# Rotary attention with quantised branch, then thresholded attention and channel mixing

A Trainium2 kernel in raw Bass, and a series of changes to it. Each change is traced through the code, then its result is given.

The kernel keeps all eight batches in `x_sb` and runs in two phases. First four engines software-pipeline 64 head pairs of causal rotary attention: the tensor engine multiplies split high and low halves, the vector engine adds biases and takes maxima, the scalar engine computes exponentials, and Pool rotates and normalises. After each batch's eight pairs a `tail` adds the quantised product and the output projection into `x_sb`. A second loop over batches then does layernorm, a thresholded attention and a gated channel mix, reusing the same PSUM banks. Counting semaphores, incremented by the producing instructions and compared with thresholds computed from the pair or batch index, order the engines.

## The inputs

The reference program's inputs, by name, type and shape:

~~~text
L0_attn_x: float32 [8, 512, 256]
L0_attn_Wq: float32 [256, 1024]
L0_attn_bq: float32 [1024]
L0_attn_Wk: float32 [256, 1024]
L0_attn_bk: float32 [1024]
L0_attn_Wv: float32 [256, 1024]
L0_attn_bv: float32 [1024]
L0_attn_Wo: float32 [1024, 256]
L0_attn_bo: float32 [256]
L0_ffn_weight_int8: int8 [256, 256]
L0_ffn_weight_scale: float32 [256, 1]
L0_ffn_bias: float32 [256]
L1_attn_compare_left: float32 [256, 64]
L1_attn_compare_right: float32 [256, 64]
L1_attn_threshold: float32 [1]
L1_attn_gate_bias: float32 [1]
L1_ffn_W_r: float32 [256, 256]
L1_ffn_W_k: float32 [256, 256]
L1_ffn_W_v: float32 [256, 256]
L1_ffn_mu_r: float32 [256]
L1_ffn_mu_k: float32 [256]
~~~

## The kernel

This version passes the check below. Parts that the changes do not touch are left out, as marked.

~~~python
import concourse.bass as bass
from concourse import mybir
from contextlib import ExitStack
NB = 8
SQ = 512
D = 256
H = 16
L = 64
P = 128
NT = SQ // P
KT = D // P
NP = H // 2
EPS = 1e-5
MAGIC = 1.5 * 2.0 ** 23
MASKED = -1e30
OFF = [P * i * (i + 1) // 2 for i in range(NT + 1)]
TOFF = [sum(P * (NT - a) for a in range(j)) for j in range(NT + 1)]
G_Q, G_K, G_V, G_O, G_L, G_R, G_WR, G_WK, G_WV = range(9)
NG = 9
C_QK = 0
C_V = C_QK + KT * NP * D
C_O = C_V + KT * H * L
C_LR = C_O + NP * D
C_WR = C_LR + KT * 4 * L
C_WK = C_WR + KT * D
C_WV = C_WK + KT * D
C_END = C_WV + KT * D
V_BV, V_BO, V_FB, V_FS, V_MUR, V_MUK, V_END = 0, 8, 10, 12, 14, 16, 18
def build(nc, x_d, weights_d, w8_d, bqk_d, vec_d, thr_d, gate_d, tab_d, out_d):
    f32, f16, bf16 = mybir.dt.float32, mybir.dt.float16, mybir.dt.bfloat16
    i8, i32, u32 = mybir.dt.int8, mybir.dt.int32, mybir.dt.uint32
    ALU = mybir.AluOpType
    ACT = mybir.ActivationFunctionType
    AX = mybir.AxisListType
# ... lines 35 to 38 left out
    with ctx:
        def sb(name, shape, dt):
            return ctx.enter_context(nc.sbuf_tensor(name, shape, dt))
        def sem(name):
            return ctx.enter_context(nc.semaphore(name))
# ... lines 44 to 75 left out
        ARENA = 84 * 1024 // 4 + 128
        arena = sb("arena", [P, ARENA], f32)
        def carver():
            at = [0]
            def carve(cols, dt=f32):
                words = (cols * (4 if dt == f32 else 2) + 3) // 4
                a = arena[:, at[0]:at[0] + words]
                at[0] += words
                assert at[0] <= ARENA, at[0]
                return a if dt == f32 else a.bitcast(dt)
            return carve
        banks = [ctx.enter_context(nc.psum_tensor(f"bank{i}", [P, 512], f32)) for i in range(8)]
# ... lines 88 to 154 left out
        xth_done = sem("xth_done")
        xtl_done = sem("xtl_done")
        amax_done = sem("amax_done")
        wmax_done = sem("wmax_done")
# ... lines 159 to 172 left out
        ra_done = sem("ra_done")
        ro_done = sem("ro_done")
        vh_done = sem("vh_done")
        vl_done = sem("vl_done")
# ... lines 177 to 188 left out
        oth_done = sem("oth_done")
        otl_done = sem("otl_done")
        f_mm = sem("f_mm")
        f_done = sem("f_done")
        wo_mm = sem("wo_mm")
        y_done = sem("y_done")
        yt_mm = sem("yt_mm")
        x1_done = sem("x1_done")
        dve_passed = sem("dve_passed")
        pool_passed = sem("pool_passed")
        d3 = sem("d3")
        xn3_done = sem("xn3_done")
# ... lines 201 to 247 left out
        def ffn_w(w, c):
            return w[:, c:c + KT * D].rearrange("p (k c) -> p k c", k=KT)
        def wgroup(w, g):
            if g in (G_Q, G_K):
                return w[:, C_QK:C_V].rearrange("p (a q c) -> p a q c", q=2, c=P)[:, :, g - G_Q, :]
            if g in (G_L, G_R):
                return w[:, C_LR:C_WR].rearrange("p (k a c) -> p k a c", k=KT, a=2)[:, :, g - G_L, :]
            a, b = {G_V: (C_V, C_O), G_O: (C_O, C_LR), G_WR: (C_WR, C_WK), G_WK: (C_WK, C_WV),
                    G_WV: (C_WV, C_END)}[g]
            return w[:, a:b].unsqueeze(1)
        proj, trb, sx, sy, sz, pt0, pt1, ob = banks
        S_ORDER = [1, 0, 2, 3]
        s_tile = {3: sx[:, 0:512], 0: sy[:, 0:128], 2: sy[:, 128:512], 1: sz[:, 0:256]}
        S_BANK = {1: 1, 0: 2, 2: 2, 3: 3}
# ... lines 262 to 269 left out
            sp.dma_start(bqk[:].rearrange("p n q c -> p (n q c)"),
                         bqk_d.partition_broadcast(P)).then_inc(c_loaded, 16)
            sp.dma_start(thr[:], thr_d.partition_broadcast(P)).then_inc(c_loaded, 16)
            sp.dma_start(gate[:], gate_d.partition_broadcast(P)).then_inc(c_loaded, 16)
            with sp.Fori(0, NB) as b:
                for u in range(2):
                    sp.wait_ge(o3_done, 2 * b + u + 1)
                    sp.dma_start(out_v[:, ds(b * NT + 2 * u, 2), :],
                                 x_sb[:, ds(b * NT + 2 * u, 2), :]).then_inc(stored[u], 16)
            for u in range(2):
                sp.wait_ge(stored[u], 16 * NB)
        @block.gpsimd
        def _(pool):
            pool.memset(ident[:], 0.0).then_inc(consts, 1)
            pool.memset(identb[:], 0.0).then_inc(consts, 1)
            pool.memset(maskb[:], 0.0).then_inc(consts, 1)
            pool.wait_ge(consts, 3)
            for m in (ident, identb):
                pool.affine_select(out=m[:], in_=m[:], compare_op=ALU.not_equal, fill=1.0, base=0,
                                   pattern=[[-1, P]], channel_multiplier=1).then_inc(consts, 1)
            pool.affine_select(out=maskb[:], in_=maskb[:], compare_op=ALU.is_ge, fill=MASKED, base=0,
                               pattern=[[-1, P]], channel_multiplier=1).then_inc(consts, 1)
            pool.wait_ge(wmax_done, NG)
            pool.partition_all_reduce(wall[:], wmax[:], P, bass.bass_isa.ReduceOp.absmax).then_inc(wall_done, 1)
            for g in range(NG):
                pool.wait_ge(whi_done, g + 1)
                pool.tensor_tensor(wgroup(wl, g), wgroup(wst, g), wgroup(wh, g), ALU.subtract).then_inc(wlo_done, 1)
            pool.wait_ge(xm_done, 1)
            pool.partition_all_reduce(xmax[:], xmax1[:], P, bass.bass_isa.ReduceOp.absmax).then_inc(xall_done, 1)
            def rope(n, w, par):
                pool.wait_ge(ro_done, 2 * n + w)
                pool.wait_ge(t_done, 2 * n + w + 1)
                pool.tensor_tensor(ra.rearrange("p (g h i) -> p g h i", h=2, i=L),
                                   tb[w].rearrange("p (g h i) -> p g h i", h=2, i=L),
                                   cosq[:, 2 * w:2 * w + 2].rearrange("p t q i -> p (t q) i").unsqueeze(2)
                                   .broadcast_to([P, 4, 2, L]), ALU.mult).then_inc(ra_done, 1)
                pool.wait_ge(ra_done, 2 * n + w + 1)
                pool.wait_ge(rb_done, 2 * n + w + 1)
                dst = ro[par][:, 2 * w:2 * w + 2]
                a, z = (s.rearrange("p (t c) -> p t c", t=2) for s in (ra, rb[w]))
                pool.tensor_tensor(dst[:, :, 0:2 * L], a[:, :, 0:2 * L], z[:, :, 0:2 * L], ALU.add)
                for h in range(2):
                    k = slice((2 + h) * L, (3 + h) * L)
                    last = pool.tensor_tensor(
                        dst[:, :, (2 + 2 * h) * L:(4 + 2 * h) * L].rearrange("p t (d i) -> p t d i", d=2),
                        a[:, :, k].unsqueeze(2).broadcast_to([P, 2, 2, L]),
                        z[:, :, k].unsqueeze(2).broadcast_to([P, 2, 2, L]), ALU.add)
                last.then_inc(ro_done, 1)
            def normalise(g, slot):
                pool.wait_ge(rc_done, g + 1)
                pool.sem_inc(pool_passed, 1)
                for i in range(NT):
                    last = pool.tensor_scalar(pr[slot][:, OFF[i]:OFF[i + 1]], pr[slot][:, OFF[i]:OFF[i + 1]],
                                              rc[:, slot, i:i + 1], 1.0, ALU.mult, ALU.mult)
                last.then_inc(norm_done, 1)
            def body(n, u, qk_next=True, more=True):
                normalise(2 * n + 1, 2 * u + 1)
                if qk_next:
                    rope(n + 2, 0, u)
                if more:
                    normalise(2 * n + 2, (2 * u + 2) % 4)
                if qk_next:
                    rope(n + 2, 1, u)
            rope(0, 0, 0)
            rope(0, 1, 0)
            rope(1, 0, 1)
            normalise(0, 0)
            rope(1, 1, 1)
            with pool.Fori(0, NB * NP // 2 - 1) as m:
                body(2 * m, 0)
                body(2 * m + 1, 1)
            body(NB * NP - 2, 0, qk_next=False)
            body(NB * NP - 1, 1, qk_next=False, more=False)
            with pool.Fori(0, NB) as b:
                pool.wait_ge(xf3_done, KT * (b + 1))
                pool.sem_inc(pool_passed, 1)
                for a in range(4):
                    pool.tensor_scalar(mixt[:, a, :], xf3[:, a % 2, 0:SQ], omu[:, a:a + 1], 1.0,
                                       ALU.mult, ALU.mult).then_inc(mixt_done, 1)
                for i in range(NT):
                    pool.wait_ge(rc3_done, b * NT + i + 1)
                    pool.wait_ge(pm3_done, b * NT + i + 1)
                    pool.sem_inc(pool_passed, 1)
                    pool.tensor_scalar(pr3[i], pr3[i], rc3[:, i:i + 1], 1.0, ALU.mult, ALU.mult).then_inc(norm3_done, 1)
        @block.scalar
        def _(act):
            for b in range(NB):
                if b >= 2:
                    act.wait_ge(x_loaded[b % 2], 16 * (b // 2))
                act.dma_start(x_sb[:, b * NT:(b + 1) * NT, :], x_v[:, b * NT:(b + 1) * NT, :]).then_inc(x_loaded[b % 2], 16)
            act.wait_ge(consts, 6)
            act.activation(nm3[:, 0:1], ident[:, 0:1], ACT.Exp)
            with act.Fori(0, NB // 2) as m:
                for u in range(2):
                    b = 2 * m + u
                    for k in range(KT):
                        act.wait_ge(xt1_done, KT * b + k + 1)
                        act.activation(xth[:, k, ds(b * SQ, SQ)], banks[2 * u + k][:], ACT.Copy).then_inc(xth_done, 1)
            act.wait_ge(setup_done, 1)
            for g in range(NG):
                act.activation(wgroup(wst, g), wgroup(wst, g), ACT.Copy, scale=inv[:, g:g + 1]).then_inc(wn_done, 1)
                act.wait_ge(wn_done, g + 1)
                act.activation(wgroup(wh, g), wgroup(wst, g), ACT.Copy).then_inc(whi_done, 1)
            act.wait_ge(c_loaded, 16 * 6)
            act.activation(w8[:], w8st.rearrange("p (k c w) -> p k c w", k=KT, w=2)[:, :, :, 0], ACT.Copy).then_inc(whi_done, 1)
            def stack_high(n, w):
# ... lines 376 to 381 left out
            def v_high(n, par):
                act.wait_ge(v_done, n + 1)
                act.activation(vh[par].rearrange("p t c -> p (t c)"), proj[:], ACT.Copy).then_inc(vh_done, 1)
            def exps(g, slot, tiles):
                for i in tiles:
                    act.wait_ge(max_done, 4 * g + {1: 1, 0: 3, 2: 3, 3: 4}[i])
                    act.activation(pr[slot][:, OFF[i]:OFF[i + 1]], s_tile[i], ACT.Exp, bias=nm[:, slot, i:i + 1],
                                   accum_out=sm[:, slot, i:i + 1]).then_inc(exp_done, 1)
            def pt_high(n, j, h):
                act.wait_ge(pt_done, 8 * n + 2 * j + h + 1)
                act.activation(pth[h][:, TOFF[j]:TOFF[j + 1]], banks[5 + h][:, 0:P * (NT - j)],
                               ACT.Copy).then_inc(pth_done, 1)
            def body(n, u, p, more=True):
                if more:
                    stack_high(n + 1, 0)
                pt_high(n, 0, 0)
                pt_high(n, 0, 1)
                if more:
                    stack_high(n + 1, 1)
                pt_high(n, 1, 0)
                pt_high(n, 1, 1)
                if more:
                    exps(2 * n + 2, (2 * u + 2) % 4, [1, 0, 2, 3])
                    stack_high(n + 1, 2)
                    v_high(n + 1, 1 - u)
                pt_high(n, 2, 0)
                pt_high(n, 2, 1)
                if more:
                    exps(2 * n + 3, (2 * u + 3) % 4, [1, 0, 2])
                pt_high(n, 3, 0)
                pt_high(n, 3, 1)
                if more:
                    exps(2 * n + 3, (2 * u + 3) % 4, [3])
                act.wait_ge(av_done, n + 1)
                act.activation(oth[:, ds(p, 1), :], ob[:], ACT.Identity, bias=bvs[:, ds(p, 1)]).then_inc(oth_done, 1)
            def tail(b):
                for k in range(KT):
                    act.wait_ge(f_mm, KT * b + k + 1)
                    act.activation(ff[k], (trb, proj)[k][:], ACT.Identity, scale=wsx[:, k:k + 1],
                                   bias=fbo[:, k:k + 1]).then_inc(f_done, 1)
# ... lines 422 to 443 left out
                    act.activation(xf3[:, k, 1:SQ + 1], banks[k][:], ACT.Copy).then_inc(xf3_done, 1)
                for s, dst in enumerate((ls3, rh3)):
                    act.wait_ge(lr_mm, 2 * b + s + 1)
                    act.activation(dst, banks[2 + s][:], ACT.Copy).then_inc(lrh_done, 1)
                for a in range(4):
                    act.wait_ge(mix_done, 4 * b + a + 1)
                    act.activation(mixh[:, a, :], mix[:, a, :], ACT.Copy).then_inc(mixh_done, 1)
                for i in range(NT):
                    act.wait_ge(nb3_done, NT * b + i + 1)
                    act.activation(pr3[i], banks[2 + i % 2][:], ACT.Exp, bias=nb3[:, i:i + 1], scale=sc_c[:, 0:1],
                                   accum_out=sm3[:, i:i + 1]).then_inc(exp3_done, 1)
                for k in range(KT):
                    act.wait_ge(r_mm, KT * b + k + 1)
                    act.activation(rg[:, k, :], banks[6 + k][:], ACT.Exp, scale=sc_nr[:, 0:1]).then_inc(er_done, 1)
                for k in range(KT):
                    act.wait_ge(k_mm, KT * b + k + 1)
                    act.activation(kr[:, k, :], banks[6 + k][:], ACT.Relu, scale=sc[:, G_WK:G_WK + 1]).then_inc(kr_done, 1)
                for j in range(NT):
                    act.wait_ge(pt3_mm, NT * b + j + 1)
                    act.activation(pt3h[:, j, :], banks[j % 2][:], ACT.Copy).then_inc(pt3h_done, 1)
                for k in range(KT):
                    act.wait_ge(kk_done, KT * b + k + 1)
                    act.activation(kkh[:, k, :], kk[:, k, :], ACT.Copy).then_inc(kkh_done, 1)
        @block.vector
        def _(dve):
            steps = [0]
            def link(s, ins):
                steps[0] += 1
                ins.then_inc(s, 1)
                dve.wait_ge(s, steps[0])
            dve.wait_ge(w_loaded, 32)
            for g in range(NG):
                dve.tensor_reduce(wmax[:, g:g + 1], wgroup(wst, g), AX.XY, ALU.max,
                                  apply_absolute_value=True).then_inc(wmax_done, 1)
            NEWTON = 3
            LN = 11 + 3 * NEWTON
            def layernorm(s, base, tiles, st, mv, nw, out, done):
                for c in range(NT):
                    dve.bn_stats(st[:, c, :], x_sb[:, ds(tiles + c, 1), :].rearrange("p a d -> p (a d)")).then_inc(s, 1)
                for c in range(NT):
                    dve.wait_ge(s, base + c + 1)
                    dve.sem_inc(dve_passed, 1)
                    dve.bn_aggr(mv[:, c, :], st[:, c, :]).then_inc(s, 1)
                dve.wait_ge(s, base + 8)
                var, y0, t1, t2 = mv[:, :, 1], nw[:, 0, :], nw[:, 1, :], nw[:, 2, :]
                dve.tensor_scalar(t1, var, EPS, None, ALU.add).then_inc(s, 1)
                dve.wait_ge(s, base + 9)
                dve.tensor_scalar(y0.bitcast(u32), t1.bitcast(u32), 1, None, ALU.logical_shift_right).then_inc(s, 1)
                dve.wait_ge(s, base + 10)
                dve.tensor_scalar(y0.bitcast(i32), y0.bitcast(i32), -1.0, float(0x5F3759DF), ALU.mult, ALU.add).then_inc(s, 1)
                dve.wait_ge(s, base + 11)
                for r in range(NEWTON):
                    dve.tensor_tensor(t2, y0, y0, ALU.mult).then_inc(s, 1)
                    dve.wait_ge(s, base + 12 + 3 * r)
                    dve.scalar_tensor_tensor(out=t2, in0=t2, scalar=-0.5, in1=t1, op0=ALU.mult, op1=ALU.mult).then_inc(s, 1)
                    dve.wait_ge(s, base + 13 + 3 * r)
                    dve.scalar_tensor_tensor(out=y0, in0=t2, scalar=1.5, in1=y0, op0=ALU.add, op1=ALU.mult).then_inc(s, 1)
                    dve.wait_ge(s, base + 14 + 3 * r)
                for c in range(NT):
                    last = dve.tensor_scalar(out[:, c, :], x_sb[:, ds(tiles + c, 1), :].rearrange("p a d -> p (a d)"),
                                             mv[:, c, 0:1], y0[:, c:c + 1], ALU.subtract, ALU.mult)
                last.then_inc(done, 1)
            def xt_low(b, u):
                for k in range(KT):
                    dve.wait_ge(xth_done, KT * b + k + 1)
                    dve.tensor_tensor(xtl[:, k, ds(b * SQ, SQ)], banks[2 * u + k][:], xth[:, k, ds(b * SQ, SQ)],
                                      ALU.subtract).then_inc(xtl_done, 1)
            with dve.Fori(0, NB // 2) as m:
                for u in range(2):
# ... lines 513 to 546 left out
            def bias(n, w, p):
                dve.wait_ge(qk_done, 2 * n + w + 1)
                dve.tensor_tensor(tb[w].rearrange("p (t c) -> p t c", t=2), proj[:].rearrange("p (t c) -> p t c", t=2),
                                  bqk[:, ds(p, 1)].rearrange("p n q c -> p n (q c)").broadcast_to([P, 2, D]),
                                  ALU.add).then_inc(t_done, 1)
            def swap(n, w):
                dve.wait_ge(t_done, 2 * n + w + 1)
                dve.tensor_tensor(rb[w].rearrange("p (g s i) -> p g s i", s=2, i=L // 2),
                                  tb[w].rearrange("p (g s i) -> p g s i", s=2, i=L // 2)[:, :, ::-1, :],
                                  sinq[:, 2 * w:2 * w + 2].rearrange("p t q h (s i) -> p (t q h) s i", s=2),
                                  ALU.mult).then_inc(rb_done, 1)
# ... lines 558 to 564 left out
            def v_low(n, par):
                dve.wait_ge(vh_done, n + 1)
                dve.tensor_tensor(vl[par].rearrange("p t c -> p (t c)"), proj[:], vh[par].rearrange("p t c -> p (t c)"),
                                  ALU.subtract).then_inc(vl_done, 1)
            def maxima(g, slot):
                for i in S_ORDER:
                    dve.wait_ge(s_done, 3 * g + S_BANK[i])
                    dve.tensor_reduce(nm[:, slot, i:i + 1], s_tile[i], AX.X, ALU.max, negate=True).then_inc(max_done, 1)
            def inverse(g, slot):
                dve.wait_ge(exp_done, 4 * g + 4)
                dve.reciprocal(rc[:, slot, :], sm[:, slot, :]).then_inc(rc_done, 1)
            def pt_low(n, j, h):
                dve.wait_ge(pth_done, 8 * n + 2 * j + h + 1)
                dve.tensor_tensor(ptl[h][:, TOFF[j]:TOFF[j + 1]], banks[5 + h][:, 0:P * (NT - j)],
                                  pth[h][:, TOFF[j]:TOFF[j + 1]], ALU.subtract).then_inc(ptl_done, 1)
            def body(n, u, p, p2=None, more=True):
                qk_next = p2 is not None
                if qk_next:
                    dve.wait_ge(ro_done, 2 * n + 3)
                    bias(n + 2, 0, p2)
                if more:
                    stack_low(n + 1, 0)
                pt_low(n, 0, 0)
                pt_low(n, 0, 1)
                if qk_next:
                    swap(n + 2, 0)
                if more:
                    stack_low(n + 1, 1)
                pt_low(n, 1, 0)
                pt_low(n, 1, 1)
                if more:
                    maxima(2 * n + 2, (2 * u + 2) % 4)
                    stack_low(n + 1, 2)
                    v_low(n + 1, 1 - u)
                    inverse(2 * n + 2, (2 * u + 2) % 4)
                pt_low(n, 2, 0)
                pt_low(n, 2, 1)
                if more:
                    maxima(2 * n + 3, (2 * u + 3) % 4)
                pt_low(n, 3, 0)
                pt_low(n, 3, 1)
                if qk_next:
                    dve.wait_ge(ro_done, 2 * n + 4)
                    bias(n + 2, 1, p2)
                if more:
                    inverse(2 * n + 3, (2 * u + 3) % 4)
                if qk_next:
                    swap(n + 2, 1)
                dve.wait_ge(oth_done, n + 1)
                dve.scalar_tensor_tensor(out=otl[:, ds(p, 1), :].rearrange("p n s -> p (n s)"), in0=ob[:],
                                         scalar=bvs[:, ds(p, 1)], in1=oth[:, ds(p, 1), :].rearrange("p n s -> p (n s)"),
                                         op0=ALU.add, op1=ALU.subtract).then_inc(otl_done, 1)
            def quantise(b):
                dve.tensor_tensor(xqf, xth[:, :, ds(b * SQ, SQ)], xtl[:, :, ds(b * SQ, SQ)],
# ... lines 619 to 625 left out
            def tail(b, last=False):
                for k in range(KT):
                    dve.wait_ge(wo_mm, KT * b + k + 1)
                    dve.wait_ge(f_done, KT * b + k + 1)
                    dve.scalar_tensor_tensor(out=ff[k], in0=(trb, proj)[k][:], scalar=sc_vo[:, 0:1], in1=ff[k],
                                             op0=ALU.mult, op1=ALU.add).then_inc(y_done, 1)
                for w in range(2):
                    dve.wait_ge(yt_mm, 2 * b + w + 1)
                    tiles = x_sb[:, ds(b * NT + 2 * w, 2), :]
                    dve.tensor_tensor(tiles, (trb, proj)[w][:].rearrange("p (t d) -> p t d", t=2), tiles,
                                      ALU.add).then_inc(x1_done, 1)
                if not last:
                    quantise(b + 1)
            quantise(0)
            for n in range(2):
                for w in range(2):
                    bias(n, w, n)
                    swap(n, w)
                    if n == 0 and w == 1:
                        v_low(0, 0)
                        stack_low(0, 0)
                        for h in range(2):
                            stack_low(0, 1 + h)
                            maxima(h, h)
                            inverse(h, h)
            with dve.Fori(0, NB - 1) as b:
                with dve.Fori(0, NP // 2) as m:
                    nxt = ((m + 1) % (NP // 2)) * 2
                    body(b * NP + 2 * m, 0, 2 * m, nxt)
                    body(b * NP + 2 * m + 1, 1, 2 * m + 1, nxt + 1)
                tail(b)
            with dve.Fori(0, NP // 2 - 1) as m:
                body((NB - 1) * NP + 2 * m, 0, 2 * m, 2 * m + 2)
                body((NB - 1) * NP + 2 * m + 1, 1, 2 * m + 1, 2 * m + 3)
            body(NB * NP - 2, 0, NP - 2)
            body(NB * NP - 1, 1, NP - 1, more=False)
            tail(NB - 1, last=True)
            dve.wait_ge(x1_done, 2 * NB)
            dve.memset(xf3[:, :, 0:1], 0.0)
            with dve.Fori(0, NB) as b:
                layernorm(d3, LN * b, b * NT, st3, mv3, nw3, xn3, xn3_done)
                dve.wait_ge(xn3h_done, b + 1)
                dve.wait_ge(xn3_done, b + 1)
                dve.tensor_tensor(xn3l, xn3, xn3h, ALU.subtract).then_inc(xn3l_done, 1)
                for k in range(KT):
                    dve.wait_ge(xf3_done, KT * b + k + 1)
                    dve.tensor_tensor(xt3l[:, k, :], banks[k][:], xt3h[:, k, :], ALU.subtract).then_inc(xt3l_done, 1)
                dve.wait_ge(lrh_done, 2 * b + 1)
                dve.tensor_tensor(ls3[L:P], banks[2][L:P, :], ls3[L:P], ALU.subtract).then_inc(lrl_done, 1)
                dve.wait_ge(lrh_done, 2 * b + 2)
                dve.tensor_tensor(rl3, banks[3][:], rh3, ALU.subtract).then_inc(lrl_done, 1)
                for a in range(4):
                    dve.wait_ge(mixt_done, 4 * b + a + 1)
                    dve.scalar_tensor_tensor(out=mix[:, a, :], in0=xf3[:, a % 2, 1:SQ + 1],
                                             scalar=vec[:, V_MUR + a:V_MUR + a + 1], in1=mixt[:, a, :],
                                             op0=ALU.mult, op1=ALU.add).then_inc(mix_done, 1)
                for a in range(4):
                    dve.wait_ge(mixh_done, 4 * b + a + 1)
                    dve.tensor_tensor(mixl[:, a, :], mix[:, a, :], mixh[:, a, :], ALU.subtract).then_inc(mixl_done, 1)
                def top(i):
                    dve.wait_ge(c_mm, NT * b + i + 1)
                    dve.tensor_reduce(nm3[:, i:i + 1], banks[2 + i % 2][:], AX.X, ALU.max).then_inc(nb3_step, 1)
                    dve.wait_ge(nb3_step, 2 * (NT * b + i) + 1)
                    dve.tensor_scalar(nb3[:, i:i + 1], nm3[:, i:i + 1], sc_c[:, 0:1], gate[:, 0:1],
                                      ALU.mult, ALU.add).then_inc(nb3_step, 1)
                    dve.wait_ge(nb3_step, 2 * (NT * b + i) + 2)
                    dve.tensor_scalar(nb3[:, i:i + 1], nb3[:, i:i + 1], -1.0, gate[:, 0:1],
                                      ALU.mult, ALU.add).then_inc(nb3_done, 1)
                def gated(i):
                    dve.wait_ge(exp3_done, NT * b + i + 1)
                    dve.reciprocal(rc3[:, i:i + 1], sm3[:, i:i + 1]).then_inc(rc3_done, 1)
                    dve.scalar_tensor_tensor(out=pr3[i], in0=banks[2 + i % 2][:], scalar=thr_c[:, 0:1], in1=pr3[i],
                                             op0=ALU.is_gt, op1=ALU.mult).then_inc(pm3_done, 1)
# ... lines 699 to 714 left out
                    dve.reciprocal(rg[:, k, :], rg[:, k, :]).then_inc(rg_done, 1)
                for j in range(NT):
                    dve.wait_ge(pt3h_done, NT * b + j + 1)
                    dve.tensor_tensor(pt3l[:, j, :], banks[j % 2][:], pt3h[:, j, :], ALU.subtract).then_inc(pt3l_done, 1)
                for k in range(KT):
                    dve.wait_ge(kkh_done, KT * b + k + 1)
                    dve.tensor_tensor(kkl[:, k, :], kk[:, k, :], kkh[:, k, :], ALU.subtract).then_inc(kkl_done, 1)
                for k in range(KT):
                    dve.wait_ge(vv_mm, KT * b + k + 1)
                    dve.wait_ge(rg_done, KT * b + k + 1)
                    dve.scalar_tensor_tensor(out=y3[:, k, :], in0=banks[6 + k][:], scalar=sc[:, G_WV:G_WV + 1],
                                             in1=rg[:, k, :], op0=ALU.mult, op1=ALU.mult).then_inc(y3a_done, 1)
                for k in range(KT):
                    dve.wait_ge(av3_mm, KT * b + k + 1)
                    dve.wait_ge(y3a_done, KT * b + k + 1)
                    dve.tensor_tensor(y3[:, k, :], banks[4 + k][:], y3[:, k, :], ALU.add).then_inc(y3_done, 1)
                for w in range(2):
                    dve.wait_ge(yt3_mm, 2 * b + w + 1)
                    tiles = x_sb[:, ds(b * NT + 2 * w, 2), :]
                    dve.tensor_tensor(tiles, banks[6 + w][:].rearrange("p (t d) -> p t d", t=2), tiles,
                                      ALU.add).then_inc(o3_done, 1)
        @block.tensor
        def _(pe):
            pe.wait_ge(consts, 6)
            with pe.Fori(0, NB // 2) as m:
                for u in range(2):
                    b = 2 * m + u
                    pe.wait_ge(xn1_done, b + 1)
                    for k in range(KT):
                        if u == 0:
                            pe.wait_ge(xtl_done, 2 * KT * m)
                        for c in range(NT):
                            last = pe.transpose(banks[2 * u + k][:, c * P:(c + 1) * P], xn1[u][:, c, k * P:(k + 1) * P], ident[:])
                        last.then_inc(xt1_done, 1)
            def product(out, pairs, inc):
                for a, (lhs, rhs) in enumerate(pairs):
                    last = pe.matmul(out, lhs, rhs, start=(a == 0), stop=(a == len(pairs) - 1))
                if inc is not None:
                    last.then_inc(inc, 1)
            def qk(n, w, b, p, free):
                if free is not None:
                    pe.wait_ge(*free)
                for c in range(2):
                    t0 = b * SQ + (2 * w + c) * P
                    pairs = []
                    for k in range(KT):
                        xh_, xl_ = xth[:, k, ds(t0, P)], xtl[:, k, ds(t0, P)]
                        wh_, wl_ = wqk_h[:, k, ds(p, 1), :], wqk_l[:, k, ds(p, 1), :]
                        pairs += [(xh_, wh_), (xh_, wl_), (xl_, wh_)]
                    product(proj[:, c * D:(c + 1) * D], pairs, qk_done if c == 1 else None)
            def v(n, b, p, free):
                pe.wait_ge(*free)
                for c in range(NT):
                    t0 = b * SQ + c * P
                    pairs = []
                    for k in range(KT):
                        xh_, xl_ = xth[:, k, ds(t0, P)], xtl[:, k, ds(t0, P)]
                        wh_, wl_ = wv_h[:, k, ds(p, 1), :], wv_l[:, k, ds(p, 1), :]
                        pairs += [(xh_, wh_), (xh_, wl_), (xl_, wh_)]
                    product(proj[:, c * P:(c + 1) * P], pairs, v_done if c == NT - 1 else None)
            def tr(n, w, par):
                if w == 0:
                    pe.wait_ge(ro_done, 2 * n + 2)
                pe.wait_ge(stl_done, 3 * n + w)
                for c in range(NT):
                    last = pe.transpose(trb[:, c * P:(c + 1) * P], ro[par][:, c, w * P:(w + 1) * P], ident[:])
                last.then_inc(tr_done, 1)
            def scores(n, h, first=False):
                g = 2 * n + h
                pe.wait_ge(stl_done, 3 * n + h + 2)
                for i in S_ORDER:
                    if not (first and h == 0) and i != 2:
                        pe.wait_ge(exp_done, 4 * g - 4 + {1: 1, 0: 3, 3: 4}[i])
                    out, q = s_tile[i], qs[h][:, i * P:(i + 1) * P]
                    pe.matmul(out, q, kh[h][:, 0:(i + 1) * P], start=True, stop=False)
                    pe.matmul(out, q, kl[h][:, 0:(i + 1) * P], start=False, stop=False)
                    last = pe.matmul(out[:, i * P:(i + 1) * P], identb[:], maskb[:], start=False, stop=True)
                    if i != 0:
                        last.then_inc(s_done, 1)
            def pt(n, j, h, slot):
                if j == 0:
                    pe.wait_ge(norm_done, 2 * n + h + 1)
                else:
                    pe.wait_ge(ptl_done, 8 * n + 2 * j + h - 1)
                for i in range(j, NT):
                    last = pe.transpose(banks[5 + h][:, (i - j) * P:(i - j + 1) * P],
                                        pr[slot][:, OFF[i] + j * P:OFF[i] + (j + 1) * P], ident[:])
                last.then_inc(pt_done, 1)
            def av(n, j, u):
                pe.wait_ge(ptl_done, 8 * n + 2 * j + 2)
                if j == 0:
                    pe.wait_ge(vl_done, n + 1)
                    pe.wait_ge(otl_done, n)
                for a, (vv, pp) in enumerate(((vh, pth), (vl, pth), (vh, ptl))):
                    for h in range(2):
                        last = pe.matmul(ob[h * L:(h + 1) * L, j * P:SQ], vv[u][:, j, h * L:(h + 1) * L],
                                         pp[h][:, TOFF[j]:TOFF[j + 1]], start=(j == 0 and a == 0),
                                         stop=(j == NT - 1 and a == 2), skip_group_check=True)
                if j == NT - 1:
                    last.then_inc(av_done, 1)
            def body(n, u, batches, ahead=None, nxt=None):
                s0, s1 = 2 * u, 2 * u + 1
                pe.wait_ge(x1_done, 2 * batches)
                if ahead is not None:
                    qk(n + 2, 0, *ahead, (t_done, 2 * n + 4))
                if nxt is not None:
                    tr(n + 1, 0, 1 - u)
                pt(n, 0, 0, s0)
                pt(n, 0, 1, s1)
                if nxt is not None:
                    tr(n + 1, 1, 1 - u)
                av(n, 0, u)
                pt(n, 1, 0, s0)
                pt(n, 1, 1, s1)
                if nxt is not None:
                    scores(n + 1, 0)
                    tr(n + 1, 2, 1 - u)
                av(n, 1, u)
                if nxt is not None:
                    v(n + 1, *nxt, (t_done, 2 * n + (5 if ahead is not None else 4)))
                pt(n, 2, 0, s0)
                pt(n, 2, 1, s1)
                av(n, 2, u)
                if nxt is not None:
                    scores(n + 1, 1)
                pt(n, 3, 0, s0)
                pt(n, 3, 1, s1)
                if ahead is not None:
                    qk(n + 2, 1, *ahead, (vl_done, n + 2))
                av(n, 3, u)
            def tail(b, last=False):
                n = NP * b + NP - 1
                pe.wait_ge(stl_done, 3 * n + (3 if last else 6))
                pe.wait_ge(xq_done, b + 1)
                product(trb[:], [(w8[:, k, 0:P], xq[:, k, :]) for k in range(KT)], f_mm)
                pe.wait_ge(t_done, 2 * n + (2 if last else 6))
                product(proj[:], [(w8[:, k, P:D], xq[:, k, :]) for k in range(KT)], f_mm)
                pe.wait_ge(otl_done, n + 1)
                for c in range(KT):
                    pe.wait_ge(f_done, KT * b + c + 1)
                    cols = slice(c * P, (c + 1) * P)
                    product((trb, proj)[c][:], [q for p in range(NP) for q in (
                        (wo_h[:, p, cols], oth[:, p, :]), (wo_h[:, p, cols], otl[:, p, :]),
                        (wo_l[:, p, cols], oth[:, p, :]))], wo_mm)
                pe.wait_ge(y_done, KT * b + KT)
                for w in range(2):
                    for t in range(2):
                        for c in range(KT):
                            last_t = pe.transpose((trb, proj)[w][:, t * D + c * P:t * D + (c + 1) * P],
                                                  ff[c][:, (2 * w + t) * P:(2 * w + t + 1) * P], ident[:])
                    last_t.then_inc(yt_mm, 1)
            pe.wait_ge(whi_done, NG + 1)
            pe.wait_ge(wlo_done, NG)
            pe.wait_ge(xtl_done, KT * NB)
            qk(0, 0, 0, 0, None)
            qk(0, 1, 0, 0, (t_done, 1))
            v(0, 0, 0, (t_done, 2))
            tr(0, 0, 0)
            tr(0, 1, 0)
            scores(0, 0, first=True)
            tr(0, 2, 0)
            scores(0, 1)
            qk(1, 0, 0, 1, (vl_done, 1))
            qk(1, 1, 0, 1, (t_done, 3))
            with pe.Fori(0, NB - 1) as b:
                with pe.Fori(0, NP // 2) as m:
                    nb, nx = b + (m + 1) // (NP // 2), ((m + 1) % (NP // 2)) * 2
                    n = b * NP + 2 * m
                    body(n, 0, b, (nb, nx), (b, 2 * m + 1))
                    body(n + 1, 1, b, (nb, nx + 1), (nb, nx))
                tail(b)
            b = NB - 1
            with pe.Fori(0, NP // 2 - 1) as m:
                n = b * NP + 2 * m
                body(n, 0, b, (b, 2 * m + 2), (b, 2 * m + 1))
                body(n + 1, 1, b, (b, 2 * m + 3), (b, 2 * m + 2))
            body(NB * NP - 2, 0, b, None, (b, NP - 1))
            body(NB * NP - 1, 1, b)
            tail(b, last=True)
            def ffn3(w_at, hi, lo, c):
                wh_, wl_ = ffn_w(wh, w_at), ffn_w(wl, w_at)
                cols = slice(c * P, (c + 1) * P)
                return [q for k in range(KT) for q in ((wh_[:, k, cols], hi(k)), (wh_[:, k, cols], lo(k)),
                                                       (wl_[:, k, cols], hi(k)))]
            pe.wait_ge(x1_done, 2 * NB)
            with pe.Fori(0, NB) as b:
                pe.wait_ge(xn3_done, b + 1)
                for k in range(KT):
                    for c in range(NT):
                        last = pe.transpose(banks[k][:, c * P:(c + 1) * P], xn3[:, c, k * P:(k + 1) * P], ident[:])
                    last.then_inc(tr3_mm, 1)
                pe.wait_ge(xt3l_done, KT * (b + 1))
                for s in range(2):
                    pairs = []
                    for k in range(KT):
                        a, z = lr_h[:, k, s, :], lr_l[:, k, s, :]
                        pairs += [(a, xt3h[:, k, :]), (a, xt3l[:, k, :]), (z, xt3h[:, k, :])]
                    product(banks[2 + s][:], pairs, lr_mm)
                def compare(i):
                    product(banks[2 + i % 2][:], [(ls3[:, i * P:(i + 1) * P], rh3), (ls3[:, i * P:(i + 1) * P], rl3)], c_mm)
                pe.wait_ge(lrl_done, 2 * (b + 1))
                compare(0)
                compare(1)
                pe.wait_ge(mixl_done, 4 * (b + 1))
                for c in range(KT):
                    product(banks[6 + c][:], ffn3(C_WR, lambda k: mixh[:, k, :], lambda k: mixl[:, k, :], c), r_mm)
                for i in range(2, 4):
                    pe.wait_ge(pm3_done, NT * b + i - 1)
                    compare(i)
                for c in range(KT):
                    pe.wait_ge(er_done, KT * b + c + 1)
                    product(banks[6 + c][:], ffn3(C_WK, lambda k: mixh[:, KT + k, :], lambda k: mixl[:, KT + k, :], c), k_mm)
                def pt3(j):
                    for i in range(NT):
                        last = pe.transpose(banks[j % 2][:, i * P:(i + 1) * P], pr3[i][:, j * P:(j + 1) * P], ident[:])
                    last.then_inc(pt3_mm, 1)
                def av3(j):
                    pe.wait_ge(pt3l_done, NT * b + j + 1)
                    pe.wait_ge(xn3l_done, b + 1)
                    for c in range(KT):
                        cols = slice(c * P, (c + 1) * P)
                        for a, (vv, pp) in enumerate(((xn3h, pt3h), (xn3l, pt3h), (xn3h, pt3l))):
                            last = pe.matmul(banks[4 + c][:], vv[:, j, cols], pp[:, j, :], start=(j == 0 and a == 0),
                                             stop=(j == NT - 1 and a == 2))
                        if j == NT - 1:
                            last.then_inc(av3_mm, 1)
# ... lines 941 to 965 left out
def kernel(**inputs):
# ... lines 967 to 970 left out
    def rows(w):
        return w.reshape(-1, P, w.shape[1]).transpose(1, 0, 2).reshape(P, -1)
    def paired(w):
        return np.swapaxes(w.reshape(w.shape[:-1] + (H, L // 2, 2)), -1, -2).reshape(w.shape[:-1] + (NP, 1, 2 * L))
# ... lines 975 to 989 left out
    args = [nc.dram_tensor("in_" + k, v.shape, mybir.dt.from_np(v.dtype), kind="ExternalInput").ap() for k, v in arrays.items()]
    out = nc.dram_tensor("out", (NB * SQ, D), mybir.dt.float32, kind="ExternalOutput").ap()
# ... lines 992 to 995 left out
~~~

## The check

Each version is built for the chip and then run in the instruction-level simulator with its race detector on. The run must end, and the outputs must be finite and agree with the reference within bounds. A version can fail by a data race (a PSUM bank conflict among them), a semaphore race, a deadlock, NaN or inf, wrong values, a read of memory that it has not written, or a refusal by the build. The simulator fills memory that was never written with NaN and refuses most reads of bytes that still belong to an earlier tile.

## Change 1, to the kernel above

~~~diff
--- before.py
+++ after.py
@@ -297,7 +297,8 @@
             pool.wait_ge(xm_done, 1)
             pool.partition_all_reduce(xmax[:], xmax1[:], P, bass.bass_isa.ReduceOp.absmax).then_inc(xall_done, 1)
             def rope(n, w, par):
-                pool.wait_ge(ro_done, 2 * n + w)
+                if not (isinstance(n, int) and n == 0 and w == 0):
+                    pool.wait_ge(ro_done, 2 * n + w)
                 pool.wait_ge(t_done, 2 * n + w + 1)
                 pool.tensor_tensor(ra.rearrange("p (g h i) -> p g h i", h=2, i=L),
                                    tb[w].rearrange("p (g h i) -> p g h i", h=2, i=L),
@@ -471,6 +472,9 @@
                 steps[0] += 1
                 ins.then_inc(s, 1)
                 dve.wait_ge(s, steps[0])
+            dve.sem_inc(x1_done, 1)
+            dve.sem_inc(otl_done, 1)
+            dve.sem_inc(xtl_done, 1)
             dve.wait_ge(w_loaded, 32)
             for g in range(NG):
                 dve.tensor_reduce(wmax[:, g:g + 1], wgroup(wst, g), AX.XY, ALU.max,
@@ -660,7 +664,7 @@
             body(NB * NP - 2, 0, NP - 2)
             body(NB * NP - 1, 1, NP - 1, more=False)
             tail(NB - 1, last=True)
-            dve.wait_ge(x1_done, 2 * NB)
+            dve.wait_ge(x1_done, 1 + 2 * NB)
             dve.memset(xf3[:, :, 0:1], 0.0)
             with dve.Fori(0, NB) as b:
                 layernorm(d3, LN * b, b * NT, st3, mv3, nw3, xn3, xn3_done)
@@ -742,7 +746,7 @@
                     pe.wait_ge(xn1_done, b + 1)
                     for k in range(KT):
                         if u == 0:
-                            pe.wait_ge(xtl_done, 2 * KT * m)
+                            pe.wait_ge(xtl_done, 1 + 2 * KT * m)
                         for c in range(NT):
                             last = pe.transpose(banks[2 * u + k][:, c * P:(c + 1) * P], xn1[u][:, c, k * P:(k + 1) * P], ident[:])
                         last.then_inc(xt1_done, 1)
@@ -804,7 +808,7 @@
                 pe.wait_ge(ptl_done, 8 * n + 2 * j + 2)
                 if j == 0:
                     pe.wait_ge(vl_done, n + 1)
-                    pe.wait_ge(otl_done, n)
+                    pe.wait_ge(otl_done, 1 + n)
                 for a, (vv, pp) in enumerate(((vh, pth), (vl, pth), (vh, ptl))):
                     for h in range(2):
                         last = pe.matmul(ob[h * L:(h + 1) * L, j * P:SQ], vv[u][:, j, h * L:(h + 1) * L],
@@ -814,7 +818,7 @@
                     last.then_inc(av_done, 1)
             def body(n, u, batches, ahead=None, nxt=None):
                 s0, s1 = 2 * u, 2 * u + 1
-                pe.wait_ge(x1_done, 2 * batches)
+                pe.wait_ge(x1_done, 1 + 2 * batches)
                 if ahead is not None:
                     qk(n + 2, 0, *ahead, (t_done, 2 * n + 4))
                 if nxt is not None:
@@ -849,7 +853,7 @@
                 product(trb[:], [(w8[:, k, 0:P], xq[:, k, :]) for k in range(KT)], f_mm)
                 pe.wait_ge(t_done, 2 * n + (2 if last else 6))
                 product(proj[:], [(w8[:, k, P:D], xq[:, k, :]) for k in range(KT)], f_mm)
-                pe.wait_ge(otl_done, n + 1)
+                pe.wait_ge(otl_done, 1 + n + 1)
                 for c in range(KT):
                     pe.wait_ge(f_done, KT * b + c + 1)
                     cols = slice(c * P, (c + 1) * P)
@@ -865,7 +869,7 @@
                     last_t.then_inc(yt_mm, 1)
             pe.wait_ge(whi_done, NG + 1)
             pe.wait_ge(wlo_done, NG)
-            pe.wait_ge(xtl_done, KT * NB)
+            pe.wait_ge(xtl_done, 1 + KT * NB)
             qk(0, 0, 0, 0, None)
             qk(0, 1, 0, 0, (t_done, 1))
             v(0, 0, 0, (t_done, 2))
~~~

The change increments `x1_done`, `otl_done` and `xtl_done` once at the vector engine's start, raises most waits on them by one, and skips the zero-count `ro_done` wait. Two things are to be checked: whether every shifted wait matches a count its semaphore reaches at the same event as before, and whether the unshifted `pe.wait_ge(x1_done, 2 * NB)` still leads to `banks[0]` and `banks[1]` being overwritten only after `tail` has read them.

The three `dve.sem_inc` lines stand before the vector engine's first wait, so each count is one higher from the start. `xtl_done` gains KT = 2 per batch: `1 + 2 * KT * m` is the extra count plus four per trip, and `1 + KT * NB` = 17 is the extra count plus all 16. `otl_done` gains one per `body`, so `1 + n` in `av` means n slices and `1 + n + 1` in `tail` includes slice n. `x1_done` gains two per `tail`, so `1 + 2 * batches` covers the earlier batches and `1 + 2 * NB` all 16 adds. The skipped `ro_done` wait asked for zero.

On the tensor engine `2 * NB` = 16 can be met by the extra count and 15 adds, with the `w` = 1 add still reading `proj`, which is `banks[0]`. The next wait is `pe.wait_ge(xn3_done, b + 1)`. `layernorm` increments `xn3_done` behind the vector engine's wait for 17, so both banks are read before the first transpose.

Verdict: it passes the check.

Result: the version passed the check.

## Change 2, on top of change 1

~~~diff
--- before.py
+++ after.py
@@ -900,7 +900,7 @@
                 cols = slice(c * P, (c + 1) * P)
                 return [q for k in range(KT) for q in ((wh_[:, k, cols], hi(k)), (wh_[:, k, cols], lo(k)),
                                                        (wl_[:, k, cols], hi(k)))]
-            pe.wait_ge(x1_done, 2 * NB)
+            pe.wait_ge(x1_done, 1 + 2 * NB)
             with pe.Fori(0, NB) as b:
                 pe.wait_ge(xn3_done, b + 1)
                 for k in range(KT):
~~~

The change raises the tensor engine's `x1_done` wait before its last batch loop from `2 * NB` to `1 + 2 * NB`. Two things are to be checked: whether `x1_done` reaches `1 + 2 * NB` without any work that sits behind this wait, and whether the transposes into `banks[0]` and `banks[1]` start only after the last `tail` has read `proj` and `trb`.

`x1_done` receives one count from `dve.sem_inc(x1_done, 1)` and two from each `tail`. `tail` runs NB = 8 times, so the semaphore ends at 17, exactly `1 + 2 * NB`. The last two adds wait for `yt_mm` at 15 and 16. Those counts come from transposes in the tensor engine's `tail(b, last=True)`, which stands ahead of the raised wait on that queue together with the matmuls that feed it. Nothing behind the wait is needed to reach 17.

`banks[0]` is `proj` and `banks[1]` is `trb`. In the last `tail` the scalar engine reads both into `ff`, which the tensor engine awaits through `f_done`. The vector engine's multiply-add reads both, and `pe.wait_ge(y_done, KT * b + KT)` covers that. The last readers are the two adds, `trb` for `w` = 0 and `proj` for `w` = 1. Each counts when it completes, and 17 needs both. The transposes stand behind the wait, so they follow every read.

Verdict: it passes the check.

Result: the version passed the check.

## Change 3, to the kernel above

~~~diff
--- before.py
+++ after.py
@@ -297,7 +297,6 @@
             pool.wait_ge(xm_done, 1)
             pool.partition_all_reduce(xmax[:], xmax1[:], P, bass.bass_isa.ReduceOp.absmax).then_inc(xall_done, 1)
             def rope(n, w, par):
-                pool.wait_ge(ro_done, 2 * n + w)
                 pool.wait_ge(t_done, 2 * n + w + 1)
                 pool.tensor_tensor(ra.rearrange("p (g h i) -> p g h i", h=2, i=L),
                                    tb[w].rearrange("p (g h i) -> p g h i", h=2, i=L),
~~~

The change removes the wait on `ro_done` at the head of `rope`, leaving the wait on `t_done` in front of the multiply into `ra`. Two things are to be checked: whether the multiply overwrites `ra` only after the previous `rope` call's adds have read it, and whether the adds into `ro[par]` still come only after `tr` has read that buffer's earlier contents.

`ra` is one buffer that every `rope` call uses. In `rope(0, 0, 0)` the multiply fills it and three adds read it; only the last add signals, through `ro_done`. `rope(0, 1, 0)` multiplies into `ra` again behind `t_done` at 2. That count comes from `bias` for pair 0, w = 1, which waits for `qk_done` and for no add of `rope`. The deleted wait asked for `ro_done` at 1, the end of those adds. Now no semaphore separates their reads from the overwrite, which the check counts as a data race. The Trainium skill's GPSIMD page says a Q7 core starts an instruction after finishing its share of the one before; the partitions match, so by that rule each core's reads end before its overwrite.

`ro[par]` for pair n + 2 was last read by `tr(n, 2, ...)`. `qk(n + 2, 0, ...)` follows it on the tensor queue, where matmuls complete in program order. `bias` waits for that `qk_done` and raises the `t_done` that `rope` awaits, so this order stands. The race on `ra` remains.

Verdict: it fails with a data race.

Result: the version failed with a data race.

~~~text
RaceCondition: Single-core race (core 0)
WRITE(arena) without proper synchronization with prior op READ(arena) which is Pool instruction #28, but this WRITE is only synchronized with Pool instructions through #27.
Prior Instruction I-144 :  PL TensorTensor wait:S[rb_done]>=1 out=[dt.float32@arena_set:[[21632, 128], [384, 2], [1, 128]]] in=[dt.float32@arena_set+4096:[[21632, 128], [256, 2], [1, 128]], dt.float32@arena_set+4608:[[21632, 128], [256, 2], [1, 128]]] op=AluOpType.add 
Current Instruction I-148 :  PL TensorTensor wait:S[t_done]>=2 out=[dt.float32@arena_set+4096:[[21632, 128], [1, 512]]] in=[dt.float32@arena_set+3584:[[21632, 128], [1, 512]], dt.float32@cosq_set+256:[[512, 128], [64, 4], [0, 2], [1, 64]]] op=AluOpType.mult  update:S[ra_done]++1
~~~

## Change 4, on top of change 1

~~~diff
--- before.py
+++ after.py
@@ -869,7 +869,7 @@
                     last_t.then_inc(yt_mm, 1)
             pe.wait_ge(whi_done, NG + 1)
             pe.wait_ge(wlo_done, NG)
-            pe.wait_ge(xtl_done, 1 + KT * NB)
+            pe.wait_ge(xtl_done, KT * NB)
             qk(0, 0, 0, 0, None)
             qk(0, 1, 0, 0, (t_done, 1))
             v(0, 0, 0, (t_done, 2))
~~~

The change lowers the tensor engine's `xtl_done` wait before the first `qk` from `1 + KT * NB` to `KT * NB`, while the extra increment stays. Two things are to be checked: whether the last `xtl` slice is written before any `qk` or `v` reads it, and whether `scores` overwrites `banks[3]`, which is `sy`, only after the last `xt_low` has read it.

`xt_low` adds two counts per batch, and the extra one lets 16 pass with 15 writes done. The open one is batch 7, k = 1. `qk(0, 0, 0, 0, None)` reads batch 0 and writes `proj`, `banks[0]`, last read by the 13th `xt_low` write. Later products stand behind a wait for `t_done`, counted by `bias`. In the version it starts from, the first `bias` waits for a `qk_done` that stands behind all 16 `xt_low` writes, so on the in-order vector queue these come before that `bias`, or that version could not end. The first `qk` of batch 7 is pair 56, which waits for `t_done` at 112, so its slice is written.

`scores(0, 0, first=True)` is the first after this wait to write `sy`. Ahead of it on the tensor queue `qk(0, 1, 0, 0, (t_done, 1))` waits until the first `bias` is complete. The Trainium skill's PSUM page calls the vector queue strict FIFO, so the last `xt_low` read of `banks[3]` is over by then.

Verdict: it passes the check.

Result: the version passed the check.

## Change 5, on top of change 2

~~~diff
--- before.py
+++ after.py
@@ -808,7 +808,7 @@
                 pe.wait_ge(ptl_done, 8 * n + 2 * j + 2)
                 if j == 0:
                     pe.wait_ge(vl_done, n + 1)
-                    pe.wait_ge(otl_done, 1 + n)
+                    pe.wait_ge(otl_done, n)
                 for a, (vv, pp) in enumerate(((vh, pth), (vl, pth), (vh, ptl))):
                     for h in range(2):
                         last = pe.matmul(ob[h * L:(h + 1) * L, j * P:SQ], vv[u][:, j, h * L:(h + 1) * L],
~~~

The change lowers the `otl_done` wait in `av` from `1 + n` to `n`, while the extra increment at the vector engine's start stays. Two things are to be checked: whether the first matmul of `av(n, 0, u)` overwrites `ob` only after the vector engine has read it for the previous `otl` slice, and whether the scalar engine's read of `ob` into `oth` is likewise finished by then.

`otl_done` holds the start count plus one per `body`, so `pe.wait_ge(otl_done, n)` can pass with only n - 1 slices written. The same `av` call first executes `pe.wait_ge(ptl_done, 8 * n + 2 * j + 2)`, at j = 0 a wait for 8n + 2. The vector engine makes eight `pt_low` calls per `body`, so that count is `pt_low(n, 0, 1)`, inside `body` n. The `scalar_tensor_tensor` that reads `ob` for slice n - 1 ends `body` n - 1, ahead on the same queue. The Trainium skill's PSUM page calls that queue strict FIFO, so the read is over at 8n + 2. For n = 0 no slice has been read.

The scalar engine's copy of `ob` into `oth` for slice n - 1 raises `oth_done` to n. The vector engine's `dve.wait_ge(oth_done, n + 1)`, evaluated for slice n - 1, asks for that n before its own read of `ob`. The copy therefore ends before the vector read, and so before the first matmul of `av(n, 0, u)`.

Verdict: it passes the check.

Result: the version passed the check.

## Change 6, on top of change 2

~~~diff
--- before.py
+++ after.py
@@ -664,7 +664,7 @@
             body(NB * NP - 2, 0, NP - 2)
             body(NB * NP - 1, 1, NP - 1, more=False)
             tail(NB - 1, last=True)
-            dve.wait_ge(x1_done, 1 + 2 * NB)
+            dve.wait_ge(x1_done, 2 * NB)
             dve.memset(xf3[:, :, 0:1], 0.0)
             with dve.Fori(0, NB) as b:
                 layernorm(d3, LN * b, b * NT, st3, mv3, nw3, xn3, xn3_done)
~~~

The change lowers the vector engine's `x1_done` wait before the `xf3` memset from `1 + 2 * NB` to `2 * NB`, while the extra increment stays. Two things are to be checked: whether the last `tail` add into `x_sb` has landed before `layernorm` reads those tiles, and whether the `xf3` memset and the `layernorm` outputs touch arena bytes only after their earlier users have finished.

The lowered wait is met by the start count and 15 adds, leaving open the `w` = 1 add of the last `tail`, which writes `x_sb` tiles 30 and 31. `layernorm` for batch b reads tiles 4b to 4b + 3, so batch 0 reads tiles 0 to 3, finished when `x1_done` was 3. Tiles 30 and 31 are read for b = 7. Long before, in batch 0, the vector engine waits for `av3_mm`, which the tensor engine increments behind `pe.wait_ge(x1_done, 1 + 2 * NB)`, a count that includes the last add.

The last add itself waits for `yt_mm` at 16, and that wait precedes the memset on the vector queue. Count 16 ends the tensor engine's last `tail`, behind its matmuls on `oth` and `otl`, its `f_done` wait for the scalar engine and its `y_done` wait for the vector writes of `ff`. Pool's `normalise` feeds earlier transposes through `norm_done`. Only the add stays open, and it uses `proj`, a PSUM bank, and `x_sb`, which stays live until the final store.

Verdict: it passes the check.

Result: the version passed the check.
